# A change to a kernel

A Trainium2 kernel in raw Bass. Each change is traced through the code before it is run; then its result is given, and at the end why.

## The inputs

From the reference program:

~~~python
kernel_name = 'mk_recurrent_d4_jaxref_r8_c0a422'
~~~

The reference program's inputs, by name, type and shape:

~~~text
L0_attn_hidden_states: float32 [2, 1024, 128]
L0_attn_w_q: float32 [32, 128]
L0_attn_w_k: float32 [32, 128]
L0_attn_w_v: float32 [32, 128]
L0_attn_w_o: float32 [128, 32]
L0_attn_gate: float32 [1]
L0_attn_memory: float32 [32, 32]
L0_attn_memory_norm: float32 [32]
L0_ffn_cond: float32 [4, 512, 64]
L0_ffn_mask: float32 [4, 512]
L0_ffn_W_shared: float32 [128, 128]
L0_ffn_W_expert: float32 [128, 128]
L0_ffn_W_gate: float32 [128, 7]
L0_ffn_bias: float32 [128]
L1_attn_W_in: float32 [128, 512]
L1_attn_b_in: float32 [512]
L1_attn_W_xp: float32 [256, 64]
L1_attn_b_xp: float32 [64]
L1_attn_W_dt: float32 [256, 128]
L1_attn_b_dt: float32 [128]
L1_attn_W_out: float32 [256, 128]
L1_attn_b_out: float32 [128]
L1_attn_A_log: float32 [64]
L1_attn_D: float32 [128]
L1_ffn_norm_weight: float32 [128]
L1_ffn_router_w: float32 [8, 128]
L1_ffn_sw1: float32 [128, 512]
L1_ffn_sb1: float32 [512]
L1_ffn_sw2: float32 [512, 128]
L1_ffn_sb2: float32 [128]
L1_ffn_ew1: float32 [8, 128, 512]
L1_ffn_eb1: float32 [8, 512]
L1_ffn_ew2: float32 [8, 512, 128]
L1_ffn_eb2: float32 [8, 128]
L2_attn_w_G: float32 [8, 4, 128]
L2_attn_b_G: float32 [8, 4]
L2_attn_w_K: float32 [8, 64, 128]
L2_attn_w_V: float32 [8, 64, 128]
L2_attn_w_Q: float32 [8, 64, 128]
L2_attn_w_O: float32 [512, 128]
L2_attn_init_K_rec: float32 [4, 32, 64]
L2_attn_init_V_rec: float32 [4, 32, 64]
L2_ffn_W_r: float32 [128, 128]
L2_ffn_W_k: float32 [128, 128]
L2_ffn_W_v: float32 [128, 128]
L2_ffn_mu_r: float32 [128]
L2_ffn_mu_k: float32 [128]
L3_attn_w_qkv: float32 [192, 128]
L3_attn_w_out: float32 [128, 64]
L3_attn_b_out: float32 [128]
L3_ffn_router_w: float32 [16, 128]
L3_ffn_router_bias: float32 [16]
L3_ffn_up_proj: float32 [16, 128, 64]
L3_ffn_gate_proj: float32 [16, 128, 64]
L3_ffn_down_proj: float32 [16, 64, 128]
L3_ffn_sh_gate: float32 [128, 128]
L3_ffn_sh_up: float32 [128, 128]
L3_ffn_sh_down: float32 [128, 128]
~~~

## The kernel

This version passes the check below. Parts that the changes do not touch are left out, as marked.

~~~python
from contextlib import ExitStack
import numpy as np
import concourse.bass as bass
from concourse import mybir
ALU = mybir.AluOpType
ACT = mybir.ActivationFunctionType
AX = mybir.AxisListType
F32 = mybir.dt.float32
BF16 = mybir.dt.bfloat16
U32 = mybir.dt.uint32
B, T, D = 2, 1024, 128
P = 128
GT = 512
G = T // GT
CT = 128
C = GT // CT
# ... lines 17 to 24 left out
SB = 4
# ... lines 26 to 30 left out
def due(name, s):
    return [i for i, slot in enumerate(SLOT[name]) if slot == s]
def group(k):
    return k // NBLK * NSB + k % NBLK // SB
HJ = H1 // P
NH, NE, L, DK = 8, 4, 32, 64
NB = T // L
GB = GT // L
MB = GB // 2
E3, H3 = 16, 64
EP3 = E3 // 2
NEG = -1e30
def blocks_in(k):
# ... lines 44 to 49 stand in the diff
    "queries": [-2, 1, 1, -1, 10, 10, 10, 10],
    "gate_r": [1, 20],
    "gate_k": [4, 15],
# ... lines 53 to 65 left out
    "grown": [-1, -1, 0, 1, 6, 8, 10, 10],
    "base": [-1, 0, 4, 3, 9, 10, 11, 15],
    "weigh_v": [-1, -1, 2, 2, 7, 9, 12, 12],
    "weigh_p": [-1, -1, 5, 8, 9, 11, 14, 13],
# ... lines 70 to 76 stand in the diff
    "route_in3": [19],
    "keys_in3": [19],
    "values_in3": [20],
# ... lines 80 to 96 left out
BESIDE = {0: ("M0.0", "F1"), 1: ("M0.1", "F1"), 2: ("F1",), 3: ("F1",), 4: ("F1",), 5: ("F1",), 6: ("F1",), 7: ("F1",),
          8: ("F1",), 9: ("F1",), 10: ("F1",), 11: ("F1",), 12: ("F1",),
          23: ("M1.0",), 24: ("M1.0", "G0"), 25: ("S1.0", "G0"), 26: ("M1.0", "G0"), 27: ("S1.0", "G0"), 28: ("M1.1",),
# ... lines 100 to 111 stand in the diff
         ("gate", 1)]
SMALL0 = [("mem", DM + 1), ("wo", D)]
PACK1 = [("win", 512), ("wdt", 2 * D), ("wxp", 2 * ST), ("wout", 2 * D), ("rw", E1), ("sw1", H1), ("sw2", HJ * D)]
BIAS1 = [("bin", 4), ("bdt", 1), ("bout", 1), ("dskip", 1), ("wn", 1), ("sb1", HJ), ("sb2", 1), ("eb1", E1 * HJ)]
SMALL1 = [("alog", 1), ("bxp", 1)]
PACK2 = [("wg", 32), ("wkv", NH * 128), ("wq", NH * DK), ("wo", 4 * D), ("init", NE * L),
# ... lines 118 to 124 stand in the diff
def constants():
    k = np.arange(P)
    eye = np.eye(P, dtype=np.float32)
    c = dict(ident=eye, center=eye - np.float32(1 / D), mean=np.full((P, P), 1 / D, np.float32),
# ... lines 129 to 134 left out
    b = dict(ident=eye, above=np.where(k[None] > k[:, None], np.float32(NEG), np.float32(0)))
    return (np.concatenate([c[n].astype(np.float32) for n, _ in CONST], 1),
            np.concatenate([b[n].astype(mybir.dt.np(BF16)) for n, _ in CONSTB], 1))
def columns(pack):
    at, out = 0, {}
# ... lines 140 to 143 left out
class Steps:
    def __init__(self, sem, batch, reached):
        self.sem, self.batch, self.count, self.reached = sem, batch, 0, reached
    def step(self, *milestone, by=1):
        self.count += by
        if milestone:
            self.reached[(self.batch,) + milestone] = (self.sem.name, self.count)
        return self.sem, by
class Names:
    def __init__(self, table, now):
        self.table, self.now = table, now
# ... lines 155 to 158 left out
def four_layers(nc, known, x_in, cf, cb, p0, s0, p1, b1, s1, eb2, ew1, ew2, p2, bg, p3, wout3, out):
    everything = {}
    with ExitStack() as ctx:
        def sb(name, shape, dt=F32):
            return ctx.enter_context(nc.sbuf_tensor(name, shape, dt))
        sems = {}
        def sem(name):
            sems[name] = ctx.enter_context(nc.semaphore(name))
            return sems[name]
        def at_of(b, *milestone):
            name, value = known[(b,) + milestone] if known else ("stores", 16)
            return sems[name], value
        def packed(tile, pack):
            where, _ = columns(pack)
# ... lines 173 to 177 left out
        w1s = sb("w1s", [ST, 2])
        w_eb2 = sb("w_eb2", [P, D])[ST:ST + E1]
        w_ew2 = sb("w_ew2", [P, E1 * H1])
        kvs = w_ew2[:].rearrange("p (k b a d) -> p k b a d", k=4, a=2, d=P)
        v3 = w_ew2[:, 0:2 * C * DK].rearrange("p (c k) -> p c k", k=DK)
        arow = sb("arow", [2 * C * NE, 4, L + 1])
        work = sb("work", [P, GB * 2 * P])
        abc = work[:, 0:3 * NE * 4 * (L + 1)].rearrange("p (r m) -> p r m", r=3)
        ring1 = work[:, 0:2 * T].rearrange("p (r h) -> p r h", r=4)
        fetched = work[:, 2 * T:].rearrange("p (c k d) -> p c k d", k=2, d=P)
        slots_in = [nc.dram_tensor(f"slots_in_{n}", (NB3 * P, D), F32).ap() for n in range(B)]
        slots_out = [nc.dram_tensor(f"slots_out_{n}", (NBLK * P, D), F32).ap() for n in range(B)]
        slots_out3 = [nc.dram_tensor(f"slots_out3_{n}", (NB3 * P, D), F32).ap() for n in range(B)]
# ... lines 191 to 197 stand in the diff
        dest3 = sb("dest3", [P, B, 2, 2 * C], U32)
        block_e3 = sb("block_e3", [P, B, NB3], U32)
        w3t = sb("w3", [P, columns(HERE3)[1]])
        w_out3 = sb("w_out3", [DK, D])
        W0, S0, S1 = packed(w0t, PACK0), packed(w0s, SMALL0), packed(w1s, SMALL1)
        W1 = packed(w1t, PACK1) | packed(w1b, BIAS1)
        W2, W3 = packed(w2t, PACK2), packed(w3t, HERE3)
        const = sb("const", [P, columns(CONST)[1]])
        constb = sb("constb", [P, columns(CONSTB)[1]], BF16)
        K, KB = packed(const, CONST), packed(constb, CONSTB)
        ident = K["ident"]
# ... lines 209 to 234 left out
        def take(shape, parts=P, dt=F32):
            n = int(np.prod(shape))
            words = n if dt == F32 or dt == U32 else (n + 1) // 2
            v = room[0:parts, used[0]:used[0] + words]
            used[0] += words
            ends.append(used[0])
            if dt != F32:
                v = v.bitcast(dt)
            names = "abcdef"[:len(shape)]
            if len(shape) == 1:
                return v
            return v.rearrange(f"p ({' '.join(names)}) -> p {' '.join(names)}", **dict(zip(names, shape)))
# ... lines 247 to 323 left out
        grown = take([2, NE, 4, L + 1])
        base = take([2, NE, 4, L + 1])
# ... lines 326 to 335 left out
        of = xk
# ... lines 337 to 369 left out
        o3 = take([2, GT], DK)
        assert used[0] <= spare_b, (used[0], spare_b)
# ... lines 372 to 380 stand in the diff
        shared3 = [w1t[:, 0:T].rearrange("p (g t) -> p g t", g=G), shared_t]
        mixed3 = [w1t[:, T:2 * T].rearrange("p (g t) -> p g t", g=G), s1out]
        assert max(ends) <= ROOM, ends
        banks = ctx.enter_context(nc.psum_tensor("bank", [P, 8, GT], F32))
        bank = [banks[:, i] for i in range(8)]
        ready = {n: sem(f"loaded_{n}") for n in ("input", "second", "first", "one", "experts", "blank", "two", "three", "down")}
        stores, scattered = sem("stores"), [sem(f"scattered_{n}") for n in range(B)]
        rows_out_sem = [sem(f"rows_out_{i}") for i in range(2)]
        fetched_sem = [sem(f"fetched_{g}") for g in range(G)]
        decays_out = [sem(f"decays_out_{n}") for n in range(B)]
# ... lines 391 to 396 stand in the diff
        rows_in_sem = [sem(f"rows_in_{i}") for i in range(2)]
        once = Steps(sem("once"), 0, everything)
        once_v, once_a = Steps(sem("once_vector"), 0, everything), Steps(sem("once_scalar"), 0, everything)
        prog = {(e, l, b): Steps(sem(f"l{l}_b{b}_{e}"), b, everything) for b in range(B) for l in range(4)
                for e in ("tensor", "vector", "scalar", "gpsimd")}
        prog |= {(e, 4, 0): Steps(sem(f"blocks_{e}"), 0, everything) for e in ("tensor", "vector", "scalar")}
        def gs(g):
            return slice(g * GT, (g + 1) * GT)
        def cs(c):
            return slice(c * CT, (c + 1) * CT)
        def streams(makers, now):
            live = {}
            def advance(name):
                kept = list(now)
                now[:] = [2 if name[0] == "N" else 3 if name[0] in "ERAUBZ" else 1, int(name[1])]
                if name not in live:
                    live[name] = makers[name[0]](*[int(n) for n in name[3:]])
                next(live[name], None)
                now[:] = kept
            return advance
        with nc.Block() as block:
# ... lines 418 to 429 left out
            def _(sp):
                xv = x_in.rearrange("b p t -> (b p) t")
                ov = out.rearrange("b p t -> (b p) t")
                for name, pieces in (
                        ("input", ((const[:], cf), (xs[:, 0], xv[0:P]))),
                        ("second", ((xs[:, 1], xv[P:2 * P]),)),
# ... lines 436 to 439 left out
                    for dst, src in pieces:
                        sp.dma_start(dst, src).then_inc(ready[name], 16)
                sp.wait_ge(*at_of(0, "blank"))
                for n in range(B):
                    sp.dma_start(slots_in[n].rearrange("(b p) d -> p b d", p=P),
                                 work[:].rearrange("p (b d) -> p b d", d=P)).then_inc(ready["blank"], 16)
                for name, pieces in (("two", ((w2t[:], p2), (constb[:], cb))),):
                    for dst, src in pieces:
# ... lines 448 to 459 stand in the diff
                        sp.wait_ge(scattered[n], 16 * 4 * C)
                    if q >= 2:
                        sp.wait_ge(*at_of(0, "tr1", q - 2))
                    lo = q % NSB * SB * P
                    sp.dma_start(rows_in[:, q % 2, 0:len(ks)], slots_in[n][lo:lo + len(ks) * P].rearrange(
                        "(b p) d -> p b d", p=P)).then_inc(rows_in_sem[q % 2], 16)
                sp.wait_ge(ready["blank"], 16 * B)
                for k in range(B * NBLK):
                    n = k // NBLK
                    if k % NBLK == 0:
                        sp.wait_ge(*at_of(n, "block_e"))
                    if k >= 4:
                        sp.wait_ge(*at_of(0, "hb", k - 4, 1))
                    e = nc.values_load(block_e[0:1, n, k % NBLK:k % NBLK + 1], engines=[mybir.EngineType.SP], min_val=0,
                                       max_val=(E1 - 1) * H1)
                    sp.dma_start(ring1[:, k % 4], ew1.rearrange("p e h -> p (e h)")[:, bass.ds(e, H1)]).then_inc(
# ... lines 476 to 482 left out
                def store(n, g):
                    sp.wait_ge(*at_of(n, "x out", g))
                    sp.dma_start(ov[n * P:(n + 1) * P, gs(g)], xs[:, n, gs(g)]).then_inc(stores, 16)
                def put_decays(n):
                    sp.wait_ge(*at_of(n, "arow"))
                    sp.dma_start(decays[n].rearrange("k (e m) -> (k e) m", e=NE),
                                 arow[:].rearrange("p b t -> p (b t)")).then_inc(decays_out[n], 16)
                    sp.wait_ge(decays_out[n], 16)
                def get_decays(n, k):
                    j = n * 2 * C + k
                    if j < 3:
                        sp.wait_ge(*at_of(0, "hb", B * NBLK - 1, 1))
                    else:
                        b, before = divmod(j - 3, 2 * C)
                        sp.wait_ge(*at_of(b, "grown", before))
                        sp.wait_ge(*at_of(b, "base", before))
                    sp.dma_start(abc[:, j % 3], decays[n][k:k + 1].to_broadcast([P, NE * 4 * (L + 1)])).then_inc(
                        decays_in[j % 3], 16)
                def load_rows3(n, q):
                    if q == 0:
                        sp.wait_ge(scattered3[n], 16 * 4 * C)
                    if n or q >= 2:
                        b, before = before3(n, q)
                        sp.wait_ge(*at_of(b, "tr3", before))
                    sp.dma_start(rows_in3[:, q % 2], slots_in[n][q * SB * P:(q + 1) * SB * P].rearrange(
                        "(b p) d -> p b d", p=P)).then_inc(rows_in3_sem[q % 2], 16)
                def store_rows3(n, q):
# ... lines 510 to 530 stand in the diff
                sp.wait_ge(stores, 16 * G * B)
            @block.tensor
            def _(pe):
# ... lines 534 to 536 left out
                def at(*m):
                    return at_of(now[1], *m)
                def step(*m):
                    growing.discard((now[1],) + m)
                    return prog["tensor", now[0], now[1]].step(*m)
                def fresh(ring, *job):
                    while True:
                        i = rings[ring][turn[ring] % len(rings[ring])]
                        turn[ring] += 1
                        if owner.get(i) not in growing:
                            break
                    emptied(i)
                    owner[i] = (now[1],) + job
                    if job[0] in ("ff", "s", "o3", "eo", "pv") or job[0:2] == ("xc", 1) or (ring, job[0]) == ("misc", "xc"):
                        growing.add(owner[i])
                    reached[job + ("bank",)] = i
                    return bank[i]
# ... lines 554 to 565 left out
                def mm(o, lhsT, rhs, start=True, stop=True):
                    return nc.tensor.matmul(o, lhsT, rhs, start=start, stop=stop, skip_group_check=True)
# ... lines 568 to 738 left out
                advance = streams(dict(F=front, S=shared, C=combined, M=mamba, T=tail, N=entry2, G=gathered,
                                       E=lambda: entry3(), R=lambda: rank3(), A=lambda g: attention3(g),
                                       U=lambda g: unit3(g), B=lambda: blocks3(), Z=lambda: tail3()), now)
                def expert_blocks():
# ... lines 743 to 758 left out
                    def second(k):
                        q, n = group(k), k % NBLK % SB
                        if n == 0:
                            eo[0] = fresh("slow", "eo", q)
                        if k == 0:
                            pe.wait_ge(ready["experts"], 16)
                        e = nc.values_load(block_e[0:1, k // NBLK, k % NBLK:k % NBLK + 1], engines=[mybir.EngineType.PE],
                                           min_val=0, max_val=(E1 - 1) * H1)
                        for half in range(2):
                            pe.wait_ge(*at("hidb", k, half))
                            for j in (2 * half, 2 * half + 1):
                                i = mm(eo[0][:, cs(n)], hidb[:, k % 3, j], w_ew2[:, bass.ds(e + j * P, P)],
                                       start=j == 0, stop=j == HJ - 1)
                        i.then_inc(*step("eo_k", k))
                        if k == blocks_of(q)[-1]:
                            reached[("eo", q)] = reached[("eo_k", k)]
                            growing.discard((now[1], "eo", q))
# ... lines 776 to 806 left out
                def layer2():
# ... lines 808 to 811 left out
                    def products(i):
                        o = fresh("misc", "kv2", i)
                        for b in range(2):
                            n = 2 * i + b
                            for j in range(4):
                                last = mm(o[L * j:L * (j + 1), b * 256:(b + 1) * 256], x2[:, n * L:(n + 1) * L],
# ... lines 818 to 872 left out
                    def project(g, half):
# ... lines 874 to 876 left out
                        for j in range(2):
                            pe.wait_ge(*at("yt", 4 * g + 2 * half + j))
                        for j in range(4):
                            i = mm(pv_bank[1][:, t], W2["wo"][:, cs(j)], yt[:, j, t], start=j == 0, stop=j == 3)
                        i.then_inc(*(step("s", 2, g) if half else step()))
                    for s in SLOTS:
# ... lines 883 to 915 left out
                            values_of(i)
                        for i in due("value", s):
# ... lines 918 to 924 stand in the diff
                        i = mm(o[:, c * E3:(c + 1) * E3], xn[3][:, gs(g)][:, cs(c)], W3["rw"])
                    i.then_inc(*step("rt3", g))
                def keys_in3(g, ring):
                    mm(fresh(ring, "qk3", g)[:], W3["wqk"], xn[3][:, gs(g)]).then_inc(*step("qk3", g))
                def values_in3(g, ring):
                    o = fresh(ring, "v3", g)
                    for c in range(C):
                        i = mm(o[:, c * DK:(c + 1) * DK], xn[3][:, gs(g)][:, cs(c)], W3["wv"])
# ... lines 933 to 956 left out
                def attention3(g):
                    def score(c):
# ... lines 959 to 961 left out
                        for k in range(halves):
                            keys = min(GT, (n + 1) * CT - k * GT)
                            o = fresh("quick", "s3", n, k)
                            last = k == halves - 1
# ... lines 966 to 1001 left out
                    for c in range(C):
                        j = nc.tensor.transpose(o[0:DK, cs(c)], ot3[:, g % 2, c], ident[:])
# ... lines 1004 to 1006 left out
                    mm(fresh("slow", "s", 3, g)[:], w_out3[:], o3[:, g]).then_inc(*step("s", 3, g))
                def unit3(g):
                    xg = xn[3][:, gs(g)]
                    mm(fresh("quick", "gate3", g)[:], W3["shg"], xg).then_inc(*step("gate3", g))
                    mm(fresh("quick", "up3", g)[:], W3["shu"], xg).then_inc(*step("up3", g))
                    yield
                    pe.wait_ge(*at("hh3", g))
# ... lines 1014 to 1022 stand in the diff
                        for i in range(SB):
# ... lines 1024 to 1059 stand in the diff
                    for g in range(G):
                        pe.wait_ge(*at("acc3", g))
                        o = fresh("slow", "rt3b", g)
                        for c in range(C):
                            i = nc.tensor.transpose(o[:, cs(c)], acc3[now[1]][:, g * C + c], ident[:])
                        i.then_inc(*step("rt3b", g))
                        yield
                for n in range(B):
                    now[1] = n
                    pe.wait_ge(ready["second" if n else "input"], 16 if n else 32)
# ... lines 1070 to 1075 left out
                pe.wait_ge(ready["first"], 16 * 5)
# ... lines 1077 to 1082 left out
                pe.wait_ge(ready["one"], 32)
# ... lines 1084 to 1094 left out
            def _(act):
                now = [0, 0]
                reached = Names(everything, now)
                def at(*m):
                    return at_of(now[1], *m)
                def held(*job):
                    return known.get((now[1],) + job + ("bank",), 0)
                def psum(*job):
                    return bank[held(*job)]
                def step(*m):
                    return prog["scalar", now[0], now[1]].step(*m)
                def after(*needs):
                    s = s_now()
                    if not s.count and now[0]:
                        s = prog["scalar", now[0] - 1, now[1]]
                    if s.count:
                        act.wait_ge(s.sem, s.count)
                    for m in needs:
                        act.wait_ge(*at(*m))
                def fn(o, i, f, bias=0.0, scale=1.0, **kw):
                    return nc.scalar.activation(o, i, f, bias=bias, scale=scale, **kw)
                def square(l, g):
                    after(("xc", l, g))
                    if l:
                        before = BEFORE[l, now[1]]
# ... lines 1120 to 1183 left out
                def front():
# ... lines 1185 to 1203 left out
                    fn(pr[:], psum("rt1")[:, 0:2 * C * E1].rearrange("p (c k) -> p c k", k=E1), ACT.Exp,
                       scale=-1.0).then_inc(*step("rt1", "read"))
# ... lines 1206 to 1275 left out
                def tail():
# ... lines 1277 to 1284 left out
                    for g in range(G):
                        act.wait_ge(*at("u", g))
                        fn(acc[:, g * C:(g + 1) * C].rearrange("p c k -> p (c k)"), shared_t[:, g], ACT.Tanh,
                           scale=0.5).then_inc(*step("tz", 1, g))
# ... lines 1289 to 1306 left out
                advance = streams(dict(F=front, S=shared, C=combined, M=mamba, T=tail, N=entry2, G=gathered,
# ... lines 1308 to 1336 left out
                def gates():
# ... lines 1338 to 1345 left out
                    fn(arow[:, :, 1:L + 1], psum("g2")[0:2 * C * NE, 256:256 + P].rearrange("p (b t) -> p b t", t=L), ACT.Relu,
                       scale=-1.0, bias=1.0).then_inc(*step("arow"))
                def layer2():
                    def queries(i):
                        after(("q2", i), ("s2", MB - 1) if i >= 4 else ("chains",))
                        fn(qf[:, :, i % 4], psum("q2", i)[:].rearrange("p (l q) -> p l q", q=L), ACT.Copy,
                           scale=DK ** -0.5).then_inc(*step("qf", i))
# ... lines 1353 to 1457 left out
                def rank3():
                    n = now[1]
                    for g in range(G):
# ... lines 1461 to 1465 left out
                        fn(tok3[:, g * C:(g + 1) * C], psum("tok3", g)[:].rearrange("p (c k) -> p c k", k=P),
                           ACT.Copy).then_inc(*step("tok3", g, "read"))
                    yield
                def attention3(g):
# ... lines 1470 to 1484 left out
                    def turned(c):
                        n = g * C + c
                        halves = (n + 4) // 4
                        for k in range(halves):
                            kc = min(4, n + 1 - 4 * k)
                            after(("pt3", n, k), *([("pv3", n - 1, (n + 3) // 4 - 1)] if n else []))
                            fn(pt3[:, k, 0:kc], psum("pt3", n, k)[:, 0:kc * CT].rearrange(
                                "p (a b) -> p a b", b=CT), ACT.Copy).then_inc(*step("pt3_s", n, k))
# ... lines 1493 to 1500 left out
                    fn(o3[:, g], psum("ob3", g)[0:DK], ACT.Copy).then_inc(*step("o3_s", g))
                    reached[("ob3", g, "read")] = reached[("o3_s", g)]
                def unit3(g):
                    after(("gate3", g))
                    fn(tg3[:, g], psum("gate3", g)[:], ACT.Tanh, scale=0.5).then_inc(*step("tg3", g))
                    yield
                    after(("ff", 3, g))
                    fn(shared3[now[1]][:, g], psum("ff", 3, g)[:], ACT.Copy).then_inc(*step("ff", 3, g, "read"))
# ... lines 1509 to 1538 stand in the diff
                    for g in range(G):
                        act.wait_ge(fetched3_sem[n][g], 16 * 2 * C)
                        act.wait_ge(*at("w3"))
                        if not n:
                            act.wait_ge(scattered3[1], 16 * 4 * C)
                        for c in range(g * C, (g + 1) * C):
                            fn(acc3[n][:, c], fetched3[n][:, c, 0], ACT.Copy, scale=w3s[:, n, c, 2:3]).then_inc(
                                *step("acc3_1", g))
                        yield
                    for g in range(G):
                        act.wait_ge(*at("u3", g))
                        fn(acc3[n][:, g * C:(g + 1) * C].rearrange("p c k -> p (c k)"), shared3[n][:, g], ACT.Tanh,
                           scale=0.5).then_inc(*step("tz", 3, g))
# ... lines 1552 to 1565 left out
            def _(dve):
# ... lines 1567 to 1569 left out
                def at(*m):
                    return at_of(now[1], *m)
                def held(*job):
                    return known.get((now[1],) + job + ("bank",), 0)
                def psum(*job):
                    return bank[held(*job)]
                def step(*m):
                    return prog["vector", now[0], now[1]].step(*m)
                def after(*needs):
                    s = prog["vector", now[0], now[1]]
                    if not s.count and now[0]:
                        s = prog["vector", now[0] - 1, now[1]]
                    if s.count:
                        dve.wait_ge(s.sem, s.count)
                    for m in needs:
                        dve.wait_ge(*at(*m))
# ... lines 1586 to 1925 left out
                advance = streams(dict(F=front, S=shared, C=nothing, M=mamba, T=tail, N=entry2, G=nothing,
# ... lines 1927 to 1986 left out
                def shift(g):
                    after(*([("v2", 0)] if g else []))
                    now_, before = xn[2][:, gs(g)], xn_a[:, g * GT:(g + 1) * GT]
# ... lines 1990 to 1996 left out
                def layer2():
# ... lines 1998 to 2002 left out
                    def from_init(k):
                        dve.wait_ge(decays_in[(now[1] * 2 * C + k) % 3], 16 * ((now[1] * 2 * C + k) // 3 + 1))
                        after(("pads", k))
                        v.tensor_tensor_scan(base[:, k % 2].rearrange("p e b t -> p (e b t)"), abc[:, (now[1] * 2 * C + k) % 3],
                                             inits[:, k % 2].rearrange("p e b t -> p (e b t)"),
                                             0.0, ALU.mult, ALU.add).then_inc(*step("base", k))
# ... lines 2009 to 2041 left out
                    for s in SLOTS:
# ... lines 2043 to 2050 left out
                        for i in due("base", s):
# ... lines 2052 to 2054 left out
                        for i in due("route3", s):
                            for _ in range((1, 2, 2, 5)[i]):
                                next(routed, None)
                        for i in due("gated", s):
                            after(("r2", i, "read"), ("v2", i))
# ... lines 2060 to 2066 stand in the diff
                        for i in due("add", s):
                            add(i)
# ... lines 2069 to 2075 left out
                    for _ in routed:
# ... lines 2077 to 2114 left out
                def rank3():
# ... lines 2116 to 2118 left out
                    for k in range(2):
                        v.tensor_tensor(oh3[:, k], io.to_broadcast([P, 2 * C, E3]),
                                        idf3[:, :, k:k + 1].to_broadcast([P, 2 * C, E3]), ALU.is_equal).then_inc(*step())
# ... lines 2122 to 2157 left out
                    v.tensor_scalar(block_f3[:], block_f3[:], float(E3 - 1), None, ALU.min).then_inc(*step())
                    after()
                    v.tensor_scalar(block_e3[:, n], block_f3[:], float(2 * H3), None, ALU.mult).then_inc(*step("block_e3"))
                def attention3(g):
# ... lines 2162 to 2192 left out
                    v.tensor_scalar(mixed3[now[1]][:, g], psum("s", 3, g)[:], W3["bout"], 0.5, ALU.add, ALU.mult).then_inc(
# ... lines 2194 to 2201 left out
                    reached[("up3", g, "read")] = reached[("hh3", g)]
                    yield
# ... lines 2204 to 2224 stand in the diff
                            v.tensor_copy(rows_out3[:, q % 2], psum("eo3", q)[:].rearrange(
                                "p (b d) -> p b d", d=P)).then_inc(*step("rows_out3", q))
                            reached[("eo3", q, "read")] = reached[("rows_out3", q)]
                        yield
                def tail3():
                    n = now[1]
                    def weighed(g):
                        dve.wait_ge(fetched3_sem[n][g], 16 * 2 * C)
# ... lines 2233 to 2273 left out
            def _(pool):
                now = [1, 0]
                def at(*m):
                    return at_of(now[1], *m)
                def step(*m):
                    return prog["gpsimd", now[0], now[1]].step(*m)
# ... lines 2280 to 2329 left out
                def tail3():
# ... lines 2331 to 2333 left out
                    for c in range(2 * C):
                        for k in range(2):
                            pool.indirect_dma_start(fetched3[n][:, c, k], None, slots_out3[n],
                                                    bass.IndirectOffsetOnAxis(dest3[:, n, k, c:c + 1], 0)).then_inc(
                                                        fetched3_sem[n][c // C], 16)
                    yield
                advance = streams(dict(F=front, S=nothing, C=nothing, M=mamba, T=nothing, N=nothing, G=gathered,
# ... lines 2341 to 2355 left out
                def layer2():
                    def pads(k):
                        if k >= 2:
                            pool.wait_ge(*at("base", k - 2))
                        elif now[1]:
                            pool.wait_ge(*at_of(0, "base", 2 * C - 2 + k))
                        nc.gpsimd.tensor_copy(inits[:, k % 2, :, :, 0], W2["init"][:, 16 * k:16 * k + 16].rearrange(
                            "p (b e) -> p e b", e=NE)).then_inc(*step("pads", k))
                    def weigh(k):
                        pool.wait_ge(*at("grown", k))
# ... lines 2366 to 2384 left out
                    for s in SLOTS:
# ... lines 2386 to 2391 left out
                        for i in due("normed", s):
                            normed(i)
# ... lines 2394 to 2408 stand in the diff
                    advance(name)
    return everything
def kernel(**inputs):
# ... lines 2412 to 2460 left out
    _, known = build({})
    nc, _ = build(known)
    r = run(nc, [given], core_ids=[0])
    return np.ascontiguousarray(r.results[0]["out_x"].transpose(0, 2, 1))
~~~

## The check

Each version is built for the chip and then run in the instruction-level simulator with its race detector on. The run must end, and the outputs must be finite and agree with the reference within bounds. A version can fail by a data race, a semaphore race, a deadlock, NaN or inf, wrong values, a read of memory that it has not written, or a refusal by the build. The simulator fills memory that was never written with NaN and refuses most reads of bytes that still belong to an earlier tile.

## Change 1, to the kernel above

~~~diff
--- before.py
+++ after.py
@@ -44,6 +44,7 @@
     return range(4 * k + 1 if k else 0, 4 * k + 5)
 NB3 = 2 * T // P + E3
 NQ3 = NB3 // SB
+RING3 = 3
 def before3(n, q):
     return divmod(n * NQ3 + q - 2, NQ3)
 SLOT = {
@@ -70,7 +71,6 @@
     "add": [1, 1, 4, 7, 9, 11, 13, 15],
     "pad": [-2, 1, 2, 4, 8, 11, 11, 12],
     "gather": [0, 2, 3, 4],
-    "scatter": [0, 2, 3, 4],
     "centre3": [17],
     "variance3": [18],
     "norm3": [18],
@@ -100,12 +100,12 @@
           29: ("M1.1", "M1.0"), 30: ("C1",), 31: ("T0",), 32: ("M1.1", "T0"), 33: ("T0",), 34: ("M1.1", "T0"),
           35: ("T0",), 36: ("M1.0", "S1.0", "N0"), 37: ("S1.1", "N0"), 38: ("M1.1",), 39: ("S1.1", "N0"), 40: ("M1.0",),
           41: ("S1.1", "N0"), 42: ("M1.1", "N0"), 44: ("N0",)}
-BETWEEN = ("T1", "E0", "T1", "A0.0", "E0", "T1", "A0.0", "T1", "E0", "A0.0", "T1", "E0", "A0.0", "N1", "A0.0", "N1", "R0",
-           "A0.0", "N1", "A0.0", "A0.1", "N1", "A0.0", "R0", "A0.1", "A0.0", "N1", "R0", "A0.1", "U0.0", "N1", "A0.1", "U0.0",
-           "A0.1", "U0.1", "A0.1", "U0.1", "A0.1", "A0.1", "A0.1")
+BETWEEN = ("T1", "E0", "T1", "E0", "A0.0", "T1", "E0", "A0.0", "R0", "T1", "E0", "A0.0", "R0", "T1", "A0.0", "R0", "A0.0", "N1",
+           "A0.0", "N1", "A0.1", "A0.0", "N1", "A0.1", "A0.0", "N1", "A0.1", "U0.0", "N1", "A0.1", "U0.0", "N1",
+           "A0.1", "U0.1", "A0.1", "U0.1", "A0.1", "A0.1")
 FINAL = ("E1", "B0", "A1.0", "E1", "B0", "A1.0", "E1", "R1", "B0", "A1.0", "R1", "E1", "A1.0", "B0", "R1", "A1.0", "B0", "A1.0",
-         "B0", "U1.0", "A1.0", "B0", "U1.0", "A1.0", "B0", "A1.0", "U1.1", "B0", "U1.1", "B0", "B0", "A1.1", "B1", "A1.1", "B1", "A1.1",
-         "B1", "B1", "B1", "B1", "B1", "B1", "B1", "B1", "B1", "Z0", "A1.1", "Z0", "A1.1", "Z0", "A1.1", "Z0", "A1.1", "Z0", "A1.1",
+         "B0", "U1.0", "A1.0", "B0", "U1.0", "A1.0", "B0", "A1.0", "U1.1", "B0", "U1.1", "B0", "A1.1", "B1", "A1.1", "B1", "A1.1",
+         "B1", "B1", "B1", "B1", "B1", "B1", "B1", "B1", "Z0", "A1.1", "Z0", "A1.1", "Z0", "A1.1", "Z0", "A1.1", "Z0", "A1.1",
          "A1.1", "Z1", "Z1", "Z1", "Z1", "Z1")
 BEFORE = {(1, 0): (0, 0), (1, 1): (1, 0), (2, 0): (1, 1), (3, 0): (2, 0), (2, 1): (3, 0), (3, 1): (2, 1)}
 PACK0 = [("wqk", 2 * DM), ("wkvg", KVG), ("wsh", D), ("wex", D), ("bias", 1), ("mnorm", DM),
@@ -118,7 +118,7 @@
          ("wr", D), ("wk", D), ("wv", D), ("mur", 1), ("muk", 1)]
 PACK3 = [("wqk", 2 * DK), ("wv", DK), ("bout", 1), ("rw", E3), ("rb", E3), ("gate", E3 * H3), ("up", E3 * H3),
          ("down", EP3 * D), ("shg", D), ("shu", D), ("shd", D)]
-HERE3 = [*PACK3[0:5], ("pair", E3 * 2 * H3), *PACK3[8:]]
+HERE3 = [*PACK3[0:5], *PACK3[8:]]
 CONST = [("ident", P), ("center", P), ("mean", P), ("causal", P), ("ones", P), ("iota", NB3), ("older", L * NE),
          ("older_t", L), ("newer_t", L), ("onset", NE * 4 * (L + 1))]
 CONSTB = [("ident", P), ("above", P)]
@@ -191,7 +191,10 @@
         decays = [nc.dram_tensor(f"decays_{n}", (2 * C, NE * 4 * (L + 1)), F32).ap() for n in range(B)]
         w2t = sb("w2", [P, columns(PACK2)[1]])
         w_bg = sb("w_bg", [P, 32])
-        w_down3 = work[0:H3, 0:2 * T]
+        pairs3 = nc.dram_tensor("pairs3", (P, E3 * 2 * H3), F32).ap()
+        downs3 = nc.dram_tensor("downs3", (H3, E3 * P), F32).ap()
+        ring_pair = sb("ring_pair", [P, RING3, SB, 2, H3])
+        ring_down = sb("ring_down", [P, RING3, SB // 2, P])
         tok3 = work[:, 2 * T:3 * T].rearrange("p (c d) -> p c d", d=P)
         rows_in3 = work[:, 3 * T:].rearrange("p (q b d) -> p q b d", q=2, d=P)
         w3s = sb("w3s", [P, B, 2 * C, 4])
@@ -372,9 +375,9 @@
         used[0] = KEPT
         cols3 = take([2, SB * P])
         rows_out3 = take([2, SB, P])
-        tgb3 = take([2, SB, H3])
-        hb3 = take([2, SB, H3])
-        hhb3 = take([2, SB * P], H3)
+        tgb3 = take([2, SB * H3])
+        hb3 = take([2, SB * H3])
+        hhb3 = take([2, SB * H3])
         fetched3 = [w_ew2[:, 2 * T:].rearrange("p (c k d) -> p c k d", k=2, d=P), take([2 * C, 2, P])]
         acc3 = [work[:, 2 * T:3 * T].rearrange("p (c d) -> p c d", d=P), acc]
         assert used[0] <= L2_LOW, (used[0], L2_LOW)
@@ -391,6 +394,7 @@
         decays_in = [sem(f"decays_in_{i}") for i in range(3)]
         first_in = [sem(f"first_in_{i}") for i in range(4)]
         scattered3 = [sem(f"scattered3_{n}") for n in range(B)]
+        ring3_sem = [sem(f"ring3_{i}") for i in range(RING3)]
         rows_in3_sem = [sem(f"rows_in3_{i}") for i in range(2)]
         rows_out3_sem = [sem(f"rows_out3_{i}") for i in range(2)]
         fetched3_sem = [[sem(f"fetched3_{n}_{g}") for g in range(G)] for n in range(B)]
@@ -448,12 +452,28 @@
                         sp.dma_start(dst, src).then_inc(ready[name], 16)
                 given3 = packed(p3, PACK3)
                 head, shared = columns(PACK3[0:5])[1], columns(PACK3[8:])[1]
-                pair = W3["pair"].rearrange("p (e a h) -> p e a h", a=2, h=H3)
                 sp.dma_start(w3t[:, 0:head], p3[:, 0:head]).then_inc(ready["three"], 16)
-                for i, name in enumerate(("gate", "up")):
-                    sp.dma_start(pair[:, :, i], given3[name].rearrange("p (e h) -> p e h", h=H3)).then_inc(ready["three"], 16)
                 sp.dma_start(w3t[:, -shared:], p3[:, -shared:]).then_inc(ready["three"], 16)
                 sp.dma_start(w_out3[:], wout3).then_inc(ready["three"], 16)
+                def order_weights3():
+                    for i, name in enumerate(("gate", "up")):
+                        sp.dma_start(pairs3.rearrange("p (e a h) -> p e a h", a=2, h=H3)[:, :, i],
+                                     given3[name].rearrange("p (e h) -> p e h", h=H3)).then_inc(ready["down"], 16)
+                    for i in range(2):
+                        sp.dma_start(downs3.rearrange("h (e a d) -> h e a d", a=2, d=P)[:, :, i], given3["down"][
+                            i * H3:(i + 1) * H3].rearrange("h (e d) -> h e d", d=P)).then_inc(ready["down"], 16)
+                def load_weights3(n, q):
+                    j = n * NQ3 + q
+                    if j >= RING3:
+                        sp.wait_ge(*at_of((j - RING3) // NQ3, "eo3", (j - RING3) % NQ3))
+                    for i in range(SB):
+                        e = nc.values_load(block_e3[0:1, n, q * SB + i:q * SB + i + 1], engines=[mybir.EngineType.SP],
+                                           min_val=0, max_val=(E3 - 1) * P)
+                        half = slice(i % 2 * H3, (i % 2 + 1) * H3)
+                        sp.dma_start(ring_pair[:, j % RING3, i].rearrange("p a h -> p (a h)"),
+                                     pairs3[:, bass.ds(e, P)]).then_inc(ring3_sem[j % RING3], 16)
+                        sp.dma_start(ring_down[half, j % RING3, i // 2], downs3[:, bass.ds(e, P)]).then_inc(
+                            ring3_sem[j % RING3], 16)
                 def load_rows(q):
                     n, ks = q // NSB, blocks_of(q)
                     if q % NSB == 0:
@@ -510,21 +530,21 @@
                     sp.wait_ge(*at_of(n, "rows_out3", q))
                     sp.dma_start(slots_out3[n][q * SB * P:(q + 1) * SB * P].rearrange("(b p) d -> p b d", p=P),
                                  rows_out3[:, q % 2]).then_inc(rows_out3_sem[q % 2], 16)
+                order_weights3()
                 for n in range(B):
                     put_decays(n)
                     for k in range(2 * C):
                         get_decays(n, k)
-                for m in ("grown", "base"):
-                    sp.wait_ge(*at_of(1, m, 2 * C - 1))
-                for i in range(2):
-                    sp.dma_start(w_down3.rearrange("h (e a d) -> h e a d", a=2, d=P)[:, :, i],
-                                 given3["down"][i * H3:(i + 1) * H3].rearrange("h (e d) -> h e d", d=P)).then_inc(ready["down"], 16)
+                sp.wait_ge(ready["down"], 16 * 4)
                 for n in range(B):
-                    for q in range(NQ3 + 5):
+                    for q in range(NQ3 + 4):
+                        if q == 0:
+                            sp.wait_ge(*at_of(n, "block_e3"))
                         if q < NQ3:
+                            load_weights3(n, q)
                             load_rows3(n, q)
-                        if q >= 5:
-                            store_rows3(n, q - 5)
+                        if q >= 4:
+                            store_rows3(n, q - 4)
                 for n in range(B):
                     for g in range(G):
                         store(n, g)
@@ -918,7 +938,7 @@
                             value(i)
                 def route_in3(g, ring):
                     if g == 0:
-                        pe.wait_ge(ready["three"], 16 * 5)
+                        pe.wait_ge(ready["three"], 16 * 3)
                     pe.wait_ge(*at("xn", 3, g))
                     o = fresh(ring, "rt3", g)
                     for c in range(C):
@@ -1014,9 +1034,6 @@
                     mm(fresh("slow", "ff", 3, g)[:], W3["shd"], hh3[:, g]).then_inc(*step("ff", 3, g))
                 def blocks3():
                     n = now[1]
-                    def expert(q, i):
-                        return nc.values_load(block_e3[0:1, n, q * SB + i:q * SB + i + 1], engines=[mybir.EngineType.PE],
-                                              min_val=0, max_val=(E3 - 1) * 2 * H3)
                     def turned(q):
                         o = fresh("slow", "tr3", q)
                         pe.wait_ge(rows_in3_sem[q % 2], 16 * ((n * NQ3 + q) // 2 + 1))
@@ -1024,36 +1041,31 @@
                             j = nc.tensor.transpose(o[:, cs(i)], rows_in3[:, q % 2, i], ident[:])
                         j.then_inc(*step("tr3", q))
                     def first(q):
-                        o = fresh("quick", "pair3", q)
+                        og, ou = fresh("quick", "gate3b", q), fresh("quick", "up3b", q)
+                        j = n * NQ3 + q
+                        pe.wait_ge(ring3_sem[j % RING3], 16 * 2 * SB * (j // RING3 + 1))
                         pe.wait_ge(*at("cols3", q))
-                        for i in range(SB):
-                            e = expert(q, i)
-                            j = mm(o[:, cs(i)], cols3[:, q % 2, cs(i)], W3["pair"][:, bass.ds(e, 2 * H3)])
-                        j.then_inc(*step("pair3", q))
-                    def inner(q):
-                        o = fresh("quick", "ht3", q)
-                        pe.wait_ge(*at("hb3", q))
-                        for i in range(SB):
-                            j = nc.tensor.transpose(o[0:H3, cs(i)], hb3[:, q % 2, i], ident[:])
-                        j.then_inc(*step("ht3", q))
+                        for p in range(SB // 2):
+                            for a, o in enumerate((og, ou)):
+                                for i in (2 * p, 2 * p + 1):
+                                    last = mm(o[i % 2 * H3:(i % 2 + 1) * H3, cs(p)], ring_pair[:, j % RING3, i, a],
+                                              cols3[:, q % 2, cs(i)])
+                        last.then_inc(*step("up3b", q))
                     def second(q):
                         o = fresh("slow", "eo3", q)
                         pe.wait_ge(*at("hhb3", q))
                         for i in range(SB):
-                            e = expert(q, i)
-                            j = mm(o[:, cs(i)], hhb3[:, q % 2, cs(i)], w_down3[:, bass.ds(e, P)])
-                        j.then_inc(*step("eo3", q))
-                    if not n:
-                        pe.wait_ge(ready["down"], 32)
-                    for i in range(NQ3 + 3):
+                            half = slice(i % 2 * H3, (i % 2 + 1) * H3)
+                            last = mm(o[:, cs(i)], hhb3[half, q % 2, cs(i // 2)],
+                                      ring_down[half, (n * NQ3 + q) % RING3, i // 2])
+                        last.then_inc(*step("eo3", q))
+                    for i in range(NQ3 + 2):
                         if i < NQ3:
                             turned(i)
                         if 1 <= i <= NQ3:
                             first(i - 1)
-                        if 2 <= i <= NQ3 + 1:
-                            inner(i - 2)
-                        if i >= 3:
-                            second(i - 3)
+                        if i >= 2:
+                            second(i - 2)
                         yield
                 def tail3():
                     yield
@@ -1509,30 +1521,22 @@
                 def blocks3():
                     n = now[1]
                     act.wait_ge(*at_of(1, "x", 3, 1))
-                    for i in range(NQ3 + 2):
+                    for i in range(NQ3 + 1):
                         if i < NQ3:
                             after(("tr3", i))
                             if n or i >= 2:
                                 b, q = before3(n, i)
-                                act.wait_ge(*at_of(b, "pair3", q))
+                                act.wait_ge(*at_of(b, "up3b", q))
                             fn(cols3[:, i % 2], psum("tr3", i)[:], ACT.Copy).then_inc(*step("cols3", i))
                             reached[("tr3", i, "read")] = reached[("cols3", i)]
-                        if 1 <= i <= NQ3:
+                        if i:
                             q = i - 1
-                            after(("pair3", q))
+                            after(("up3b", q))
                             if n or q >= 2:
                                 b, before = before3(n, q)
-                                act.wait_ge(*at_of(b, "hb3", before))
-                            fn(tgb3[:, q % 2], psum("pair3", q)[:].rearrange("p (b k) -> p b k", b=SB)[:, :, 0:H3], ACT.Tanh,
-                               scale=0.5).then_inc(*step("tgb3", q))
-                        if i >= 2:
-                            q = i - 2
-                            after(("ht3", q))
-                            if n or q >= 2:
-                                b, before = before3(n, q)
-                                act.wait_ge(*at_of(b, "eo3", before))
-                            fn(hhb3[:, q % 2], psum("ht3", q)[0:H3], ACT.Copy).then_inc(*step("hhb3", q))
-                            reached[("ht3", q, "read")] = reached[("hhb3", q)]
+                                act.wait_ge(*at_of(b, "gate3b", before, "read"))
+                            fn(tgb3[:, q % 2], psum("gate3b", q)[:, 0:SB * H3], ACT.Tanh, scale=0.5).then_inc(
+                                *step("tgb3", q))
                         yield
                 def tail3():
                     n = now[1]
@@ -2060,7 +2064,7 @@
                             v.scalar_tensor_tensor(of[:], tr[:], 1.0, psum("v2", i)[:], ALU.add, ALU.mult).then_inc(*step("of", i))
                             reached[("v2", i, "read")] = reached[("of", i)]
                         for i in due("norm3", s):
-                            dve.wait_ge(ready["three"], 16 * 5)
+                            dve.wait_ge(ready["three"], 16 * 3)
                             norm(3, i)
                         for i in due("grown", s):
                             grow(i)
@@ -2204,21 +2208,21 @@
                 def blocks3():
                     n = now[1]
                     yield
-                    for i in range(1, NQ3 + 3):
+                    for i in range(1, NQ3 + 2):
                         if i <= NQ3:
                             q = i - 1
-                            pair = psum("pair3", q)[:].rearrange("p (b a k) -> p b a k", b=SB, a=2)
-                            h = hb3[:, q % 2]
                             after(("tgb3", q))
+                            v.scalar_tensor_tensor(hb3[:, q % 2], tgb3[:, q % 2], 1.0, psum("gate3b", q)[:, 0:SB * H3], ALU.add,
+                                                   ALU.mult).then_inc(*step("gate3b", q, "read"))
+                            after()
                             if n or q >= 2:
                                 b, before = before3(n, q)
-                                dve.wait_ge(*at_of(b, "ht3", before))
-                            v.scalar_tensor_tensor(h, tgb3[:, q % 2], 1.0, pair[:, :, 0], ALU.add, ALU.mult).then_inc(*step())
-                            after()
-                            v.scalar_tensor_tensor(h, h, 0.5, pair[:, :, 1], ALU.mult, ALU.mult).then_inc(*step("hb3", q))
-                            reached[("pair3", q, "read")] = reached[("hb3", q)]
-                        if i >= 3:
-                            q = i - 3
+                                dve.wait_ge(*at_of(b, "eo3", before))
+                            v.scalar_tensor_tensor(hhb3[:, q % 2], hb3[:, q % 2], 0.5, psum("up3b", q)[:, 0:SB * H3], ALU.mult,
+                                                   ALU.mult).then_inc(*step("hhb3", q))
+                            reached[("up3b", q, "read")] = reached[("hhb3", q)]
+                        if i >= 2:
+                            q = i - 2
                             after(("eo3", q))
                             if n or q >= 2:
                                 dve.wait_ge(rows_out3_sem[q % 2], 16 * ((n * NQ3 + q) // 2))
@@ -2394,15 +2398,14 @@
                         for i in due("gather", s):
                             if not now[1]:
                                 advance("G1")
-                        for i in due("scatter", s):
-                            if now[1]:
-                                advance("R0")
                 now[:] = [2, 0]
                 pool.wait_ge(ready["two"], 32)
                 pool.wait_ge(*at_of(1, "sh", 1))
                 nc.gpsimd.memset(inits[:], 0.0).then_inc(*step("inits"))
                 pool.wait_ge(*at("inits"))
                 layer2()
+                for _ in range(C):
+                    advance("R0")
                 now[:] = [2, 1]
                 layer2()
                 for name in ("R1", "R1", "R1", "R1", "Z0", "Z1"):
~~~

### Trace

1. The diff, hunk by hunk.
 - `RING3 = 3`; `"scatter"` leaves SLOT.
 - BETWEEN is reordered; FINAL loses one B0 and one B1.
 - HERE3 loses `pair`. New DRAM `pairs3` and `downs3`, new SBUF `ring_pair` and `ring_down`; `w_down3` goes.
 - `tgb3`, `hb3`, `hhb3` are reshaped. New semaphores `ring3_sem[0..2]`.
 - SP: `order_weights3`, `load_weights3`, store lag 5 to 4.
 - `ready["three"]` threshold 5 to 3, on PE and DVE.
 - PE: banks `gate3b`/`up3b` replace `pair3`; `inner` goes; `second` uses partition halves.
 - ACT and DVE `blocks3` follow. Pool runs R0 between its two `layer2()` calls.

2. Trip counts. NB3 = 2*1024/128 + 16 = 32, NQ3 = 8.
 - PE `blocks3` yields 10 times, DVE 1 + 9 = 10, ACT 9. FINAL holds ten B0 and ten B1 (two, then eight).
 - BETWEEN keeps T1 x5, E0 x4, N1 x6, R0 x3, U0 x4. A0.0 falls from 9 to 8 and A0.1 from 9 to 8, while A1.0 and A1.1 stay at 9.
 - Does attention need a ninth advance? `next(live[name], None)` tolerates surplus advances, so 9 is only an upper bound. The yields are in omitted lines (966-1001 among them), so this stays a residual risk.

3. `ready["three"]`: the head, the shared tail and `w_out3` give three increments, 48. Both waits say `16 * 3`. The slices `0:head` and `-shared:` now cover HERE3 exactly. Closed.

4. Who writes the DRAM copies? `order_weights3` issues two DMAs into `pairs3` and two into `downs3`, each adding 16 to `ready["down"]`. SP waits `16 * 4` before any `load_weights3`; 64 is the full count, so all four have landed. Layout: `pairs3` is (e, a, h) with 128 columns per expert. `downs3` is (e, a, d); expert 2e+a comes from rows a*64 of `down`, 8*128 = 1024 columns. The index in `block_e3` is expert * `2 * H3` = expert * 128, suiting both. The largest start is 1920, ending at 2048. In bounds.

5. Ring reuse. j = 0, 1, 2 fill slots 0, 1, 2. j = 3 waits `eo3` of 0; j = 8 (n = 1, q = 0) waits `eo3` of batch 0, q = 5; j = 15 waits `eo3` of batch 1, q = 4. `first(q)` reads the slot in an earlier PE trip than `second(q)`. The Trainium skill's TensorE page says matmuls start and complete in program order, so `eo3` covers both readers. Eight DMAs add 128 per load; PE waits `16 * 2 * SB * (j // RING3 + 1)`: 128 at j = 0, 384 at j = 8, 768 at j = 15. The next load in a slot follows that slot's `eo3`, so increments of two loads never mix.

6. Could SP deadlock? At q, SP waits for `eo3` q-3, made in PE trip q-1. That trip needs rows q-1 and weights q-2, both already issued. If releasing a bank needs `rows_out3` of q-4, DVE needs store q-6, while SP has issued stores through q-5. Last trip: q = 11 stores 7. For n = 1, the `block_e3` wait follows all stores of n = 0, and B1 follows every B0 in FINAL. No cycle appears.

7. `block_e3` on SP: `sp.wait_ge(*at_of(n, "block_e3"))` stands at q == 0 before the register load. PE no longer reads it in this layer. Closed.

8. `first`: the stationary operand is 128 by 64, the output is partitions 0-63 or 64-127, columns `cs(p)` for p = 0, 1. Both are legal column tiles. The four writes to `og` fill columns 0-255 on all partitions, which ACT and DVE read as `0:SB * H3` = 256. Each matmul is its own group, so cleared bits cost no sum.

9. `second`: pair i//2 on half i%2 matches `first` and the down load into `ring_down[half, ..., i // 2]`. Both operands share a partition base, K = 64. Consecutive matmuls alternate row bases 0 and 64 and write one bank. The Trainium skill's PSUM page says different row tiles writing one bank can collide on the chip, and that software must keep them apart. The code orders these writes only by the PE queue. Whether the check detects a conflict inside one engine is not shown; the columns are disjoint and arithmetic in issue order is right. This is the most serious open point.

10. Elementwise chain.
 - ACT `tgb3` waits `up3b`, which completes after the gate matmuls. DVE waits `tgb3`, writes `hb3`, steps `gate3b read`, waits on itself, then writes `hhb3` after `eo3` of q-2.
 - ACT reuses `tgb3` after `gate3b read` of q-2, and `cols3` after `up3b` of q-2.
 - `hb3` has one engine with `after()` between uses. Each DVE instruction has one PSUM tensor input. `up3b read` and `gate3b read` both exist for bank release. The two banks are never read by ACT and DVE unordered. It closes.

11. Space: the rings add 6144 + 3072 = 9216 bytes, and `pair` frees 2048 words, 8192 bytes; growth is 1 KiB. `hhb3` falls from 1024 to 512 words, so the L2_LOW assertion gains room.

12. R0 earlier. `tok3` is `work[:, 2T:3T]`, which is also the first half of `fetched`, read by T1. Now two T1 advances follow the first R0 instead of none. Does ACT overwrite `fetched` for batch 1 too soon? Three T1 advances still precede R0. The printed tail shows the `tz` loop over `acc` after its earlier part, so the fetch reads likely fall in the first advances, but the deciding waits (1277-1284, 1461-1465) are left out. No printed line shows a race.
 - FINAL already runs R1 after three E1, so three E0 before R0 matches what `rank3` accepts there.
 - Pool: R0 sits between `layer2` of batch 0 and of batch 1. Its producers are in BETWEEN, which does not show a need for pool's later work. All four advances stay, C = 4.
 - R0 scatters into `slots_in[0]`, whose layer 1 reads come earlier; `load_rows3` still waits `scattered3[n]`.

13. Weighing. The ring, its counts, the shapes and the handoffs close. Open are the row tiles of `second`, the dropped A0 advances and the reuse of `tok3`; none becomes a failure on printed lines. The riskiest new access is the refill of `ring_pair` and `ring_down`, closed by the `eo3` wait in `load_weights3`. A pass is the likelier forecast, a bank conflict or race the main alternative.

Verdict before the run: it passes the check (chance of passing: 63 in 100).

### Result

The version failed with a data race.

~~~text
PsumBankConflict: PSUM bank conflict (core 0): PE WRITE(bank) and the earlier PE WRITE(bank) both use PSUM bank 5, partitions 0-31, and nothing orders them: the earlier instruction is PE instruction #2065 and engine PE is only synchronized with PE instructions through #2044. PSUM collision: two Tensor Engine matmuls from different row tiles (stationary operands at SBUF partitions 0 and 64, tiling mode 64x128) write the same PSUM bank quadrant (partitions 0-127 and 0-127) without ordering. The PE array runs different row tiles of one tiling mode concurrently; on trn2 this is NRT error 1004 (PSUM_COLLISION) at 4 or more fp32 columns per matmul and silently wrong sums at 1-2 columns.
Prior Instruction I-6468 :  PE Matmult wait:S[l3_b0_vector]>=63 out=[dt.float32@bank_set+2560:[[4096, 128], [1, 128]]] in=[dt.float32@ring_down_set:[[768, 64], [1, 128]], dt.float32@arena_set+6784:[[26080, 64], [1, 128]]] start_tensor_calc=True stop_tensor_calc=True tile_size=(64, 128) tile_position=(0, 0) 
Current Instruction I-6469 :  PE Matmult out=[dt.float32@bank_set+2688:[[4096, 128], [1, 128]]] in=[dt.float32@ring_down_set+49152:[[768, 64], [1, 128]], dt.float32@arena_set+1675904:[[26080, 64], [1, 128]]] start_tensor_calc=True stop_tensor_calc=True tile_size=(64, 128) tile_position=(64, 0) 
~~~

## Trying a fix

Step 9 found this fault: in `second`, I-6468 (tile_position (0, 0)) and I-6469 (tile_position (64, 0)) write adjacent blocks of PSUM bank 5, with PE synchronized only through #2044. A completion wait can separate the row tiles; grouping even and odd blocks needs only one and no extra bank.

~~~diff
--- before.py
+++ after.py
@@ -1055,8 +1055,12 @@
                         o = fresh("slow", "eo3", q)
                         pe.wait_ge(*at("hhb3", q))
-                        for i in range(SB):
-                            half = slice(i % 2 * H3, (i % 2 + 1) * H3)
-                            last = mm(o[:, cs(i)], hhb3[half, q % 2, cs(i // 2)],
-                                      ring_down[half, (n * NQ3 + q) % RING3, i // 2])
+                        for a in range(2):
+                            half = slice(a * H3, (a + 1) * H3)
+                            for i in range(a, SB, 2):
+                                last = mm(o[:, cs(i)], hhb3[half, q % 2, cs(i // 2)],
+                                          ring_down[half, (n * NQ3 + q) % RING3, i // 2])
+                            if a == 0:
+                                last.then_inc(*step("eo3_even", q))
+                                pe.wait_ge(*at("eo3_even", q))
                         last.then_inc(*step("eo3", q))
                     for i in range(NQ3 + 2):
~~~

Blocks 0 and 2 use row base 0 and complete before blocks 1 and 3 use row base 64, so no two row tiles overlap in the bank. Each of the 16 calls adds one counted increment, and the wait needs only earlier PE work, so it adds no cycle. Space and output columns stay the same. `eo3` still follows all four matmuls. The early `tok3` write and the dropped A0 advances rest on left-out lines and remain the main risk. Chance of passing: 74 in 100.

The patched version passed the check.

The run confirms that one completion wait between the two row tiles removes the bank conflict and that the step counts agree; the patched version was not run on a chip. The patch cures the fault. Blocks 1 and 3 now wait for 0 and 2, which gives up any overlap between the row tiles; the ring of weights and the block pipeline stay. The printed lines show no other place to mend.

## Why change 1 failed

The rule is on the Trainium skill's PSUM page and in the message: different row tiles of one tiling mode may not write one bank and quadrant concurrently, and software must order them. Before the change, `w_down3 = work[0:H3, 0:2 * T]` and `hhb3 = take([2, SB * P], H3)` kept both operands at partition 0. A chip would be harmed: 128 columns exceed the 4 at which the page measured error 1004.

The trace in hindsight. Step 9 reached the place and cited the rule, then left it open: "Whether the check detects a conflict inside one engine is not shown; the columns are disjoint and arithmetic in issue order is right." The check's own list names a data race without exempting two writes from one engine, and the cited page makes the rule one of bank and quadrant, so disjoint columns settle nothing.

Step 13 then said "none becomes a failure on printed lines", which is false for this one: the loop over `i` and the single `o` are both printed. It also called the refill of `ring_pair` and `ring_down` the riskiest new access, although that refill is ordered by the `eo3` wait and the writes of `second` are ordered by no wait.

The counts in steps 2, 5 and 11 recount correctly. The other two points left open, the eight A0 advances and the earlier `tok3`, stand unchanged in the patched version, which passed.

To carry over. When a change puts the operands of some matmuls on other start partitions, check that matmuls from different row tiles of one tiling mode never write the same PSUM bank and quadrant without a wait for completion or an explicit drain that orders them, whatever columns they use.
